# A change to a kernel

A Trainium2 kernel in Tile. Each change is traced through the code before it is run; then its result is given, and at the end why.

## The reference

~~~python
import numpy as np
import jax
import jax.numpy as jnp
def _softmax(x, axis=-1):
    return jax.nn.softmax(x, axis=axis)
def _gelu(x):
    return jax.nn.gelu(x, approximate=True)
def _silu(x):
    return jax.nn.silu(x)
def _sigmoid(x):
    return jax.nn.sigmoid(x)
def _layernorm(x, axis=-1, eps=1e-05):
    m = jnp.mean(x, axis=axis, keepdims=True)
    v = jnp.var(x, axis=axis, keepdims=True)
    return (x - m) / jnp.sqrt(v + eps)
def _scatter_add(tgt, idx, src, axis=0):
    return tgt.at[idx].add(src)
def _segment_sum(src, seg, n):
    return jax.ops.segment_sum(src, seg, n)
kernel_name = 'mk_gnn_preln_d1_gnn_r8_3d1fe4'
def setup_inputs(seed: int=0):
    np.random.seed(seed)
    _w = jnp.asarray
    def _rec_inputs():
        import jax
        import jax.numpy as jnp
        _gk = jax.random.key(seed)
        x = -0.0002117 + 1 * jax.random.normal(jax.random.fold_in(_gk, 1), (12500, 256), jnp.float32)
        src = jax.random.randint(jax.random.fold_in(_gk, 2), (200000,), 0, 12500, jnp.int32)
        dst = jax.random.randint(jax.random.fold_in(_gk, 3), (200000,), 0, 12500, jnp.int32)
        _o = jnp.argsort(dst, stable=True)
        src = src[_o]
        dst = dst[_o]
        return (x, src, dst)
    x, src, dst = _rec_inputs()
    def _L0_gnn_setup():
        import jax, jax.numpy as jnp
        import numpy as np
        N = 12500
        D = 256
        E = 37500
        BN_EPS = 1e-05
        def _batchnorm(x, gamma, beta):
            mean = jnp.mean(x, axis=0)
            var = jnp.var(x, axis=0)
            return (x - mean) * jax.lax.rsqrt(var + BN_EPS) * gamma + beta
        key = jax.random.key(seed)
        ks = jax.random.split(key, 8)
        h = jax.random.normal(ks[0], (N, D), dtype=jnp.float32)
        edge_index = jax.random.randint(ks[1], (2, E), 0, N, dtype=jnp.int64)
        W1 = jax.random.normal(ks[2], (D, 2 * D), dtype=jnp.float32) / np.sqrt(D)
        b1 = jnp.zeros((2 * D,), dtype=jnp.float32)
        g1 = jnp.ones((2 * D,), dtype=jnp.float32)
        bt1 = jnp.zeros((2 * D,), dtype=jnp.float32)
        W2 = jax.random.normal(ks[3], (2 * D, D), dtype=jnp.float32) / np.sqrt(2 * D)
        b2 = jnp.zeros((D,), dtype=jnp.float32)
        g2 = jnp.ones((D,), dtype=jnp.float32)
        bt2 = jnp.zeros((D,), dtype=jnp.float32)
        eps_gin = jnp.zeros((), dtype=jnp.float32)
        return {'h': h, 'edge_index': edge_index, 'W1': W1, 'b1': b1, 'g1': g1, 'bt1': bt1, 'W2': W2, 'b2': b2, 'g2': g2, 'bt2': bt2, 'eps_gin': eps_gin}
    _L0_gnn_all = _L0_gnn_setup()
    _L0_gnn_in = {k: v for k, v in _L0_gnn_all.items() if k in ('W1', 'b1', 'g1', 'bt1', 'W2', 'b2', 'g2', 'bt2', 'eps_gin')}
    del _L0_gnn_all
    return {'x': x, 'src': src, 'dst': dst, 'L0_gnn_W1': _L0_gnn_in['W1'], 'L0_gnn_b1': _L0_gnn_in['b1'], 'L0_gnn_g1': _L0_gnn_in['g1'], 'L0_gnn_bt1': _L0_gnn_in['bt1'], 'L0_gnn_W2': _L0_gnn_in['W2'], 'L0_gnn_b2': _L0_gnn_in['b2'], 'L0_gnn_g2': _L0_gnn_in['g2'], 'L0_gnn_bt2': _L0_gnn_in['bt2'], 'L0_gnn_eps_gin': _L0_gnn_in['eps_gin']}
def reference(x, src, dst, L0_gnn_W1, L0_gnn_b1, L0_gnn_g1, L0_gnn_bt1, L0_gnn_W2, L0_gnn_b2, L0_gnn_g2, L0_gnn_bt2, L0_gnn_eps_gin):
    import jax
    import jax.numpy as jnp
    def _L0_gnn_ref(h, edge_index, W1, b1, g1, bt1, W2, b2, g2, bt2, eps_gin):
        import jax, jax.numpy as jnp
        import numpy as np
        N = 12500
        D = 256
        E = 37500
        BN_EPS = 1e-05
        def _batchnorm(x, gamma, beta):
            mean = jnp.mean(x, axis=0)
            var = jnp.var(x, axis=0)
            return (x - mean) * jax.lax.rsqrt(var + BN_EPS) * gamma + beta
        src, dst = (edge_index[0], edge_index[1])
        agg = jax.ops.segment_sum(h[src], dst, num_segments=N)
        z = (1.0 + eps_gin) * h + agg
        t = jnp.dot(z, W1) + b1
        t = jax.nn.relu(_batchnorm(t, g1, bt1))
        conv_out = jnp.dot(t, W2) + b2
        out = jax.nn.relu(_batchnorm(conv_out + h, g2, bt2))
        return out
    edge_index = jnp.stack([src, dst])
    h = jnp.maximum(_layernorm(x, axis=-1), 0.0)
    x = x + _L0_gnn_ref(h, edge_index, L0_gnn_W1, L0_gnn_b1, L0_gnn_g1, L0_gnn_bt1, L0_gnn_W2, L0_gnn_b2, L0_gnn_g2, L0_gnn_bt2, L0_gnn_eps_gin)
    return x
_drawn_inputs = setup_inputs
def setup_inputs(seed=0):
    import zlib
    import numpy as np
    out = dict(_drawn_inputs(seed))
    spreads = {'L0_gnn_b1': (0.0, 0.8),
     'L0_gnn_g1': (1.0, 0.2),
     'L0_gnn_bt1': (0.0, 0.302),
     'L0_gnn_b2': (0.0, 0.8),
     'L0_gnn_g2': (1.0, 0.2),
     'L0_gnn_bt2': (0.0, 0.1)}
    factors = {}
    for name, (base, spread) in spreads.items():
        noise = np.random.default_rng([zlib.crc32(name.encode()), seed]).standard_normal(out[name].shape)
        drawn = base * np.exp(spread * noise) if base else spread * noise
        out[name] = jnp.asarray(drawn.astype(out[name].dtype))
    for name, factor in factors.items():
        out[name] = (out[name] * factor).astype(out[name].dtype)
    return out
~~~

## The kernel

This version passes the check below. Parts that the changes do not touch are left out, as marked.

~~~python
import functools
from contextlib import ExitStack
import concourse.bass as bass
import concourse.tile as tile
# ... lines 5 to 10 stand in the diff
OP = mybir.AluOpType
PSUM = bass.MemoryType.PSUM
DRAM = bass.MemoryType.DRAM
P = 128
R = 4
EPS = 1e-5
GT = 12
MARGIN = 64
AHEAD = 3
LEAD = 30
EARLY = 2
FRONT = 3
RING = 3
# ... lines 24 to 30 stand in the diff
GROUP = 4
GAHEAD = 3
CLOSE = 5
@with_exitstack
def kernel_body(
    ctx: ExitStack,
    tc: tile.TileContext,
    x: bass.AP,
    src: bass.AP,
    dst: bass.AP,
    w1: bass.AP,
    b1: bass.AP,
    g1: bass.AP,
    bt1: bass.AP,
    w2: bass.AP,
    b2: bass.AP,
    g2: bass.AP,
    bt2: bass.AP,
    eps_gin: bass.AP,
    out: bass.AP,
):
    nc = tc.nc
    N, D = x.shape
    E = src.shape[0]
    H = w1.shape[1]
    DC = D // P
    HC = H // P
    CH = P * R
    NCH = -(-N // CH)
    assert N % R == 0 and E // P >= LEAD * GT
    chunks = []
    for g in range(NCH):
        rows = min(CH, N - g * CH)
        chunks.append((g * CH, rows // R))
    NTILE = -(-E // P)
    full_tiles = E // P
    left = E - full_tiles * P
    NG = -(-NTILE // GT)
    assert max(LEAD, NCH) < NG - CLOSE
    STEP = -(-N * P * GT // E)
    WIDE = P + 2 * MARGIN
    NBLK = -(-max(NTILE, NG * GT) // P)
# ... lines 73 to 79 stand in the diff
        for p0, p1 in ((0, full), (full, w)):
            if p0 == p1:
                continue
            side = table[n0 + p0 * R : n0 + p1 * R, :].rearrange("(p c) d -> p c d", c=R)
            if store:
                eng.dma_start(side, sb[p0:p1])
            else:
                eng.dma_start(sb[p0:p1], side)
# ... lines 88 to 90 left out
    diagonal = nc.vector.tensor_scalar(ident, jp, 0.0, None, op0=OP.is_equal)
# ... lines 92 to 97 left out
    shift = consts.tile([P, NG], F32, name="shift")
    base = consts.tile([P, NG], F32, name="base")
# ... lines 100 to 102 left out
    srcE = consts.tile([P, EARLY * GT], I32, name="srcE")
    srcF = consts.tile([P, 1], I32, name="srcF")
    lands = [
        (consts.tile([P, LOW, D], F32, name=f"gta{k}"), consts.tile([P, GT - LOW, D], F32, name=f"gtb{k}"))
        for k in range(EARLY)
    ]
    early = [((0, LOW, a), (LOW, GT, b)) for a, b in lands]
    def slots(ga, t, n=1):
        for lo, hi, tile_ in ga:
# ... lines 112 to 114 left out
    def slot(ga, t):
        return slots(ga, t)[:, 0, :]
    def relative(to, start):
# ... lines 118 to 132 left out
    at = 0
    for _, n in vec_list:
# ... lines 135 to 137 left out
    with ExitStack() as es:
        raw = es.enter_context(tc.tile_pool(name="raw", bufs=1))
# ... lines 140 to 157 left out
        at = 0
# ... lines 159 to 204 left out
        place = raw.tile([P, NG], I32, name="place")
        nc.gpsimd.iota(place, pattern=[[STEP, NG]], base=-MARGIN, channel_multiplier=0)
# ... lines 207 to 231 left out
        for k, (v, t0, rows, n, e) in enumerate(checks):
# ... lines 233 to 243 left out
        both = raw.tile([1, 6], F32, name="both")
        nc.vector.tensor_copy(both, pc[:1, :])
        some = raw.tile([1, 1], F32, name="some")
        nc.vector.reduce_sum(some, both, axis=mybir.AxisListType.X)
# ... lines 248 to 253 left out
    def merge(st, mv, count, upto):
# ... lines 255 to 257 left out
        both = st[:, :, upto - 1, :].rearrange("p f (k s) -> p f k s", s=3)
# ... lines 259 to 287 left out
    def layernorm(ln, xt, w, ht):
# ... lines 289 to 295 left out
        rs = ln.tile([P, R], F32, name="rs")
        nc.vector.reciprocal(rs[:w], sd[:w])
        nb = ln.tile([P, R], F32, name="nb")
        nc.vector.scalar_tensor_tensor(
            nb[:w], mv[:w, :, 0], -1.0, rs[:w], op0=OP.mult, op1=OP.mult
        )
        for c in range(R):
            nc.scalar.activation(
                ht[:w, c, :], xt[:w, c, :], AF.Relu, bias=nb[:w, c : c + 1], scale=rs[:w, c : c + 1]
            )
    def fast():
        parts = []
        for n0, w in chunks:
            n = w * R
            parts.append([(c, min(P, n - c * P)) for c in range(-(-n // P))])
        def pieces(g):
            whole = sum(rows == P for _, rows in parts[g])
            yield 0, whole, P
            for c, rows in parts[g][whole:]:
                yield c, c + 1, rows
        def carry(eng, sb, table, g, store):
            n0 = chunks[g][0]
            for c0, c1, rows in pieces(g):
                if c0 == c1:
                    continue
                side = table[n0 + c0 * P : n0 + (c1 - 1) * P + rows, :].rearrange("(c p) d -> p c d", p=rows)
                if store:
                    eng.dma_start(side, sb[:rows, c0:c1, :])
                else:
                    eng.dma_start(sb[:rows, c0:c1, :], side)
        with ExitStack() as fs:
            keep = fs.enter_context(tc.tile_pool(name="keep", bufs=1))
            norm1 = [keep.tile([P, HC], F32, name=name) for name in ("sc1", "of1", "sd1", "mean1")]
            sc1, of1 = norm1[:2]
            four_of = lambda t, at: t[:, at : at + R, :].rearrange("p a b -> p (a b)").rearrange(
                "p (d n) -> p d n", d=DC
            )
            pair0 = [four_of(lands[k][1], 0) for k in range(EARLY)] + [four_of(lands[1][0], at) for at in (0, R)]
# ... lines 334 to 341 stand in the diff
                ps_i = es.enter_context(tc.tile_pool(name="ps_i", bufs=1, space=PSUM))
                ps_s = es.enter_context(tc.tile_pool(name="ps_s", bufs=2, space=PSUM))
# ... lines 344 to 349 stand in the diff
                nc.vector.tensor_copy(col, col_i)
                row = keep.tile([P, 1], F32, name="row")
                nc.vector.tensor_copy(row, row_i)
                relative(dstT, start)
                nc.vector.tensor_scalar(shift, shift, row, None, op0=OP.add)
                moments, scaled = {}, {}
                def look(v, pairs, tag, k):
                    n = 2 * pairs
                    st = sel.tile([P, n, 3], F32, name="st" + tag, bufs=3)
                    for c in reversed(range(0, n, 2)):
                        two = slots(v, c, 2)
# ... lines 361 to 365 left out
                def root(tag, k):
                    st = moments[tag, k]
                    sd = sel.tile([P, st.shape[1]], F32, name="sd" + tag, bufs=3)
                    nc.scalar.activation(sd, st[:, :, 2], AF.Sqrt, bias=epst, scale=1.0 / D)
                    moments[tag, k] = st, sd
                def scale(tag, k):
                    st, sd = moments.pop((tag, k))
                    n = st.shape[1]
                    rs = sel.tile([P, n], F32, name="rs" + tag, bufs=3)
                    nc.vector.reciprocal(rs, sd)
                    nb = sel.tile([P, n], F32, name="nb" + tag, bufs=3)
                    nc.vector.scalar_tensor_tensor(nb, st[:, :, 1], -1.0, rs, op0=OP.mult, op1=OP.mult)
                    scaled[tag, k] = rs, nb
                def relus(v, rows, to, tag, k):
                    rs, nb = scaled.pop((tag, k))
                    for c in reversed(range(rows)):
                        nc.scalar.activation(
                            slot(to, c), slot(v, c), AF.Relu, bias=nb[:, c : c + 1], scale=rs[:, c : c + 1]
                        )
# ... lines 385 to 387 left out
                class Fetcher:
                    def __init__(self, eng, kind, table, pace, begin, end, slots, tag):
                        self.eng, self.kind, self.slots, self.tag, self.begin = eng, kind, slots, tag, begin
                        self.bytes = table.rearrange("n d -> (n d)").bitcast(U8)
                        self.over, self.per = pace
                        self.rows = P * len(slots)
                        self.groups = []
                        while True:
                            g = begin + SPARE + -(-(len(self.groups) + 1) * self.over // self.per)
                            if g >= end:
                                break
                            self.groups.append(g)
                        self.tiles, self.sems, self.sent = {}, {}, 0
                    def numbers(self):
                        self.at = sel.tile([len(self.groups), self.rows], I32, name="at_" + self.tag, bufs=1)
                        for k, g in enumerate(self.groups):
                            at = (g * GT + self.slots[0]) * P
                            nc.sync.dma_start(
# ... lines 406 to 412 stand in the diff
                        while self.sent < upto:
                            self.fetch(*divmod(self.sent, self.rows))
                            self.sent += LOADS
# ... lines 416 to 432 stand in the diff
                            tc.add_to_no_dep_group(f"{self.tag}{g}", d.ins)
                    def use(self, eng, g):
# ... lines 435 to 461 stand in the diff
                    for d in range(DC):
                        ph = ps_t.tile([P, CH], F32, name="ph")
                        for c in range(len(parts[g])):
                            nc.tensor.transpose(
                                ph[:, c * P : (c + 1) * P], ht[:, c, d * P : (d + 1) * P], ident
                            )
# ... lines 468 to 474 stand in the diff
                        else:
                            nc.vector.tensor_copy(hc[:, d, :n], ph[:, :n])
                    nc.sync.dma_start(h_cols[g, :, :, :n], hc[:, :, :n])
                groups = [(t0, min(GT, NTILE - t0)) for t0 in range(0, NTILE, GT)]
                gathered = {i: early[i] for i in range(EARLY)}
# ... lines 480 to 489 stand in the diff
                        rows = left if t == full_tiles else P
                        nc.gpsimd.indirect_dma_start(
                            out=slot(ga, t - t0)[:rows], out_offset=None, in_=x if i < LEAD else h_tab,
                            in_offset=bass.IndirectOffsetOnAxis(ap=srcT[:rows, t : t + 1], axis=0),
                        )
                    gathered[i] = ga
                def span(i):
                    return STEP * i - MARGIN, STEP * i - MARGIN + WIDE
                def width(i):
                    return min(WIDE, N - span(i)[0])
                def reach(i):
                    lo, hi = span(i)
                    return range(max(lo, 0) // CH, -(-min(hi, N) // CH))
                zc, ohs, summed, zss, ats, placed, slices = {}, {}, {}, {}, {}, {}, {}
                def z_load(c):
                    n = chunks[c][1] * R
                    zc[c] = zcp.tile([P, DC, CH], F32, name="zc")
                    nc.sync.dma_start(zc[c][:, :, :n], h_cols[c, :, :, :n])
                def z_scale(c):
                    n = chunks[c][1] * R
                    nc.scalar.activation(zc[c][:, :, :n], zc[c][:, :, :n], AF.Copy, scale=gin1)
# ... lines 511 to 524 stand in the diff
                    return halves.pop()
# ... lines 526 to 532 stand in the diff
                    at = {(k + 1) * n // (len(among) + 1): work for k, work in enumerate(among)}
                    for k, j in enumerate(order):
                        if k in at:
# ... lines 536 to 544 stand in the diff
                    w = width(i)
                    off = sel.tile([P, 1], F32, name="off")
                    nc.vector.tensor_sub(off, shift[:, i : i + 1], row)
                    to = sel.tile([P, GT], F32, name="to")
                    nc.vector.tensor_scalar(to[:, :n], dstT[:, t0 : t0 + n], off, None, op0=OP.add)
                    ohs[i] = []
                    per = GT * P // w
                    for k in range(0, n, per):
                        m = min(per, n - k)
# ... lines 554 to 560 stand in the diff
                        )
                        ohs[i] += [oh[:, j, :] for j in range(m)]
                def sums_at(i, among=()):
                    t0, n = groups[i]
# ... lines 565 to 571 stand in the diff
                    for j in reversed(range(n)):
                        if n - 1 - j in at:
# ... lines 574 to 587 stand in the diff
                    nc.vector.tensor_scalar(ats[i][:, :n], col[:, :n], shift[:, i : i + 1], None, op0=OP.is_equal)
                def put(i):
                    zs, at = zss.pop(i), ats.pop(i)
                    pz = ps_z.tile([P, DC, WIDE], F32, name="pz2")
                    n = width(i)
                    for d in range(DC):
                        nc.tensor.matmul(
                            pz[:, d, :n], lhsT=zs[:, d * P : (d + 1) * P], rhs=at[:, :n], start=True, stop=True
                        )
                    placed[i] = pz
                def add(i):
                    lo, hi = span(i)
                    pz = placed.pop(i)
                    for c in reach(i):
                        a, b = max(lo, c * CH, 0), min(hi, (c + 1) * CH, N)
                        side = zc[c][:, :, a - c * CH : b - c * CH]
                        if isinstance(pz, list):
                            for d in range(DC):
                                nc.vector.tensor_add(side[:, d, :], pz[d][:, a - lo : b - lo], side[:, d, :])
                            continue
                        nc.vector.tensor_add(side, pz[:, :, a - lo : b - lo], side)
                def slice_of(c, f):
                    n = chunks[c][1] * R
                    if c == NCH - 1 and f >= 2:
                        ph = ps_z.tile([P, DC, WIDE], F32, name="pz2").rearrange("p d w -> p (d w)")
                    else:
                        ph = ps_t.tile([P, CH], F32, name="ph")
# ... lines 615 to 622 left out
                def take(c, f, copy=nc.scalar.copy):
                    n = chunks[c][1] * R
                    ph = slices.pop((c, f))
                    nc.vector.bn_stats(st1[:, f, c, :], ph[:, :n])
                    keep_t(c, f, ph, copy, nc.scalar)
# ... lines 628 to 632 left out
                def finish(c):
# ... lines 634 to 643 left out
                    for f in range(HC):
                        keep_t(c, f, slices.pop((c, f)), nc.vector.tensor_copy, nc.sync)
                def first(c):
                    return min(i for i in range(NG) if c in reach(i))
                def last(c):
                    return max(i for i in range(NG) if c in reach(i))
                for g in range(3):
                    x_chunk(g)
                for i in range(EARLY, min(AHEAD, NG)):
# ... lines 653 to 655 left out
                for k in range(2):
                    look(gathered[k], GT // 2, "g", k)
                    root("g", k)
                scale("g", 0)
                relus(gathered[0], GT, gathered[0], "g", 0)
# ... lines 661 to 663 left out
                for c in range(NCH):
                    k = min(max(first(c) - 2, c + 2), NG - CLOSE - 1)
                    loads.setdefault(k, []).append(c)
                    scales.setdefault(min(max(first(c) + 1, c + 3), NG - CLOSE), []).append(c)
                    assert c + 1 < k <= first(c) + 4 and c < LEAD - AHEAD
                added = whole = 0
# ... lines 670 to 683 stand in the diff
                    if i + 1 < LEAD:
# ... lines 685 to 701 stand in the diff
                        look(gathered[i + 2], GT // 2, "g", i + 2)
                        root("g", i + 2)
                    if i + 1 < NCH:
                        look_chunk(i + 1)
# ... lines 706 to 713 stand in the diff
                    while last(whole) < before:
                        queue += [(whole, f) for f in range(HC)]
                        whole += 1
                    taken = queue[:1]
# ... lines 718 to 724 left out
                near = NG - CLOSE - 2
                for c, f in taken:
                    take(c, f)
                put(near - 1)
                for i in range(near, NG - CLOSE):
                    spots(i)
                DIRECT = NG - 2
                for i in range(NG - CLOSE, NG + 1):
                    if i + AHEAD < NG:
                        gather(i + AHEAD)
                    hf.step(i)
                    if i == DIRECT - 1:
                        for part, place in enumerate(pair0):
                            nc.sync.dma_start(place, t_tab[part // 2, :, part % 2 * DC : part % 2 * DC + DC, :])
                    if i < DIRECT:
                        spots(i)
                    if DIRECT <= i + 1 < NG:
# ... lines 742 to 744 left out
                    if i == NG - 1:
                        assert whole == NCH - 1
                        sums_at(i)
                        merge(st1, mv1, HC, NCH - 1)
                    while near < i:
                        if near < DIRECT:
                            hold(near)
# ... lines 752 to 778 left out
            tin = fs.enter_context(tc.tile_pool(name="tin", bufs=1, reuse_waits="tile"))
# ... lines 780 to 786 left out
            both = tin.tile([P, 2, CH], F32, name="third")
# ... lines 788 to 790 left out
            late = fs.enter_context(tc.tile_pool(name="late", bufs=1, reuse_waits="tile"))
# ... lines 792 to 795 left out
            xin = fs.enter_context(tc.tile_pool(name="xin", bufs=XIN, reuse_waits="tile"))
# ... lines 797 to 809 left out
            with tc.tile_pool(name="ps_y", bufs=2, space=PSUM, reuse_waits="tile") as ps_y:
# ... lines 811 to 817 left out
                PAIRS = NCH // 2
# ... lines 819 to 861 left out
                def spread(p):
                    a1, _, b1, _ = raw(p)
# ... lines 864 to 873 left out
                def four(d, ts, n):
                    ps = one()
# ... lines 876 to 881 left out
                def sums_of(p):
                    a1, _, b1, b2 = raw(p)
# ... lines 884 to 892 left out
                ps = two("pq", 2)
# ... lines 894 to 898 left out
                ps = two("pr", 1)
# ... lines 900 to 906 left out
                for p in range(1, PAIRS - 1):
                    a, b = 2 * p, 2 * p + 1
                    a1, a2, b1, b2 = raw(p)
                    order = (3, 1) if p < PAIRS - 2 else (1, 3)
# ... lines 911 to 967 left out
                ps = two("pq", 2)
# ... lines 969 to 998 left out
            with tc.tile_pool(name="ps_o", bufs=4, space=PSUM, reuse_waits="tile") as ps_o:
# ... lines 1000 to 1011 left out
                order = [NCH - 1, *range(NCH - 1)]
# ... lines 1013 to 1015 left out
                for k, g in enumerate(order):
                    xt = xrs[g]
# ... lines 1018 to 1041 left out
                    by_four(nc.sync, xt, out, g, store=True)
    def general():
        NT = -(-(N + P + 1) // P) * P
        agg = [dram.tile([NT, D], F32, name=f"agg{k}") for k in range(COPIES)]
        with ExitStack() as gs_:
            keep = gs_.enter_context(tc.tile_pool(name="gkeep", bufs=1))
            lower = keep.tile([P, P], F32, name="lower")
            nc.vector.tensor_scalar(lower, jp, 0.0, None, op0=OP.is_le)
            spare_i = keep.tile([P, 1], I32, name="spare_i")
            nc.gpsimd.iota(spare_i, pattern=[[0, 1]], base=N, channel_multiplier=1)
# ... lines 1052 to 1054 left out
            if left:
                full = keep.tile([P, 1], F32, name="full")
                nc.vector.memset(full, float(N + P))
                nc.vector.tensor_copy(full[:left], dstT[:left, full_tiles : full_tiles + 1])
                nc.vector.tensor_copy(dstT[:, full_tiles : full_tiles + 1], full)
            nc.vector.tensor_scalar(awayT, dstT, -1.0, spare, op0=OP.mult, op1=OP.add)
            with tc.tile_pool(name="gln", bufs=3) as ln, tc.tile_pool(name="zer", bufs=1) as zp:
                ZW = 10 * D
# ... lines 1063 to 1065 left out
                tail = NT - N
                tp = max(q for q in range(1, P + 1) if tail % q == 0)
                nc.scalar.dma_start(
                    agg[0][N:NT, :].rearrange("(p c) d -> p (c d)", p=tp), zeros[:tp, : tail // tp * D]
                )
                total = NT // P * D
                for k in range(1, COPIES):
                    for z0 in range(0, total, ZW):
                        zw = min(ZW, total - z0)
                        nc.scalar.dma_start(flat[k][:, z0 : z0 + zw], zeros[:, :zw])
                for g in range(NCH):
                    w = chunks[g][1]
                    xt = ln.tile([P, R, D], F32, name="gxt")
# ... lines 1079 to 1085 stand in the diff
            with ExitStack() as es:
                ps_row = es.enter_context(tc.tile_pool(name="ps_row", bufs=2, space=PSUM))
                ps_sum = es.enter_context(tc.tile_pool(name="ps_sum", bufs=4, space=PSUM))
                gat = es.enter_context(tc.tile_pool(name="ggat", bufs=(GAHEAD + 2) * GROUP))
                sel = es.enter_context(tc.tile_pool(name="gsel", bufs=3))
                acc = es.enter_context(tc.tile_pool(name="acc", bufs=4))
                groups = [(t, min(GROUP, NTILE - t)) for t in range(0, NTILE, GROUP)]
                assert GROUP % COPIES == 0
                gathered = {}
                def gather(i):
                    t0, n = groups[i]
                    gs = []
# ... lines 1098 to 1104 stand in the diff
                    gathered[i] = gs
                def add_up(i):
                    q, n = groups[i]
                    row = ps_row.tile([P, GROUP, P], F32, name="row")
                    for j in range(n):
# ... lines 1110 to 1112 left out
                    same = sel.tile([P, GROUP, P], F32, name="same")
                    cnt = sel.tile([P, GROUP], F32, name="gcnt")
                    for j in range(n):
                        nc.vector.scalar_tensor_tensor(
                            same[:, j, :], row[:, j, :], dstT[:, q + j : q + j + 1], lower,
                            op0=OP.is_equal, op1=OP.mult, accum_out=cnt[:, j : j + 1],
                        )
                    shift = sel.tile([P, GROUP], F32, name="shift")
                    nc.vector.scalar_tensor_tensor(
                        shift[:, :n], cnt[:, :n], 1.5, awayT[:, q : q + n], op0=OP.is_gt, op1=OP.mult
                    )
                    idx = sel.tile([P, GROUP], I32, name="idx", bufs=4)
                    nc.vector.tensor_add(idx[:, :n], shift[:, :n], dstT[:, q : q + n])
                    gs = gathered.pop(i)
                    sums = []
                    for j0 in range(0, n, 2):
                        m = min(2, n - j0)
                        ps = ps_sum.tile([P, 2, D], F32, name="ps")
                        for j in range(m):
                            nc.tensor.matmul(
                                ps[:, j, :], lhsT=same[:, j0 + j, :], rhs=gs[j0 + j], start=True, stop=True
                            )
                        sm = acc.tile([P, 2, D], F32, name="sm")
                        nc.scalar.copy(sm[:, :m, :], ps[:, :m, :])
                        sums += [sm[:, j, :] for j in range(m)]
                    for j in range(n):
                        nc.gpsimd.indirect_dma_start(
                            out=agg[j % COPIES],
                            out_offset=bass.IndirectOffsetOnAxis(ap=idx[:, j : j + 1], axis=0),
# ... lines 1142 to 1149 left out
            zT = [keep.tile([P, DC, w * R], F32, name=f"zT{g}") for g, (_, w) in enumerate(chunks)]
            with tc.tile_pool(name="zin", bufs=3) as zin, tc.tile_pool(
                name="gps_z", bufs=2, space=PSUM
            ) as ps_z, tc.tile_pool(name="gps_h", bufs=4, space=PSUM) as ps_h:
                for g in range(NCH):
                    w = chunks[g][1]
                    n = w * R
                    parts = []
                    for k in range(COPIES):
                        zt = zin.tile([P, R, D], F32, name=f"zin{k}")
                        move(nc.sync, zt, agg[k], g, store=False)
                        parts.append(zt)
                    for k in range(1, COPIES):
                        nc.vector.tensor_add(parts[0][:w], parts[0][:w], parts[k][:w])
                    pz = ps_z.tile([P, DC, CH], F32, name="gpz")
                    for d in range(DC):
                        for c in range(R):
                            nc.tensor.transpose(
                                pz[:, d, c * w : (c + 1) * w], parts[0][:w, c, d * P : (d + 1) * P],
                                ident[:w, :w],
                            )
                        nc.scalar.copy(zT[g][:, d, :], pz[:, d, :n])
                    for f in range(HC):
                        ph = ps_h.tile([P, CH], F32, name="gph")
# ... lines 1174 to 1179 left out
            sc1, of1 = norm(keep, st1, mv1, HC, g1c, bt1c, b1c, "g1")
            with tc.tile_pool(name="hin", bufs=3) as hin, tc.tile_pool(name="gtsb", bufs=2) as tsb, tc.tile_pool(
                name="ps_h2", bufs=4, space=PSUM
            ) as ps_h, tc.tile_pool(name="gps_y", bufs=4, space=PSUM) as ps_y:
                for g in range(NCH):
# ... lines 1185 to 1191 stand in the diff
                        for d in range(DC):
                            nc.tensor.matmul(
                                ph[:, :n], lhsT=w1s[:, d, f * P : (f + 1) * P], rhs=zT[g][:, d, :],
                                start=(d == 0), stop=(d == DC - 1),
# ... lines 1196 to 1199 left out
                    for d in range(DC):
                        py = ps_y.tile([P, CH], F32, name="gpy")
# ... lines 1202 to 1206 left out
                        for c in range(R):
                            nc.tensor.matmul(
                                py[:, c * w : (c + 1) * w], lhsT=hh[:w, c, d * P : (d + 1) * P],
# ... lines 1210 to 1214 left out
            with tc.tile_pool(name="gxin", bufs=4) as xin, tc.tile_pool(name="gysb", bufs=3) as ysb, tc.tile_pool(
                name="gps_o", bufs=3, space=PSUM
            ) as ps_o:
                for g in range(NCH):
                    w = chunks[g][1]
                    n = w * R
                    xt = xin.tile([P, R, D], F32, name="gxr")
                    move(nc.sync, xt, x, g, store=False)
                    yr = ysb.tile([P, DC, CH], F32, name="gyr")
# ... lines 1224 to 1227 left out
                    po = ps_o.tile([P, R, D], F32, name="gpo")
# ... lines 1229 to 1265 left out
~~~

## The check

Each version is built for the chip and then run in the instruction-level simulator with its race detector on. The run must end, and the outputs must be finite and agree with the reference within bounds. A version can fail by a data race, a semaphore race, a deadlock, NaN or inf, wrong values, a read of memory that it has not written, or a refusal by the build. The simulator fills memory that was never written with NaN and refuses most reads of bytes that still belong to an earlier tile. Tile gives a tile its slot at its first write; tiles of one tag take their slots in the order in which the code first writes them, while other ready work may be reordered; a deadlock over slots is found when the kernel is built.

## Change 1, to the kernel above

~~~diff
--- before.py
+++ after.py
@@ -5,6 +5,7 @@
 from concourse import mybir
 from concourse._compat import with_exitstack
 F32 = mybir.dt.float32
+F32R = mybir.dt.float32r
 I32 = mybir.dt.int32
 U8 = mybir.dt.uint8
 AF = mybir.ActivationFunctionType
@@ -24,7 +25,6 @@
 LOW = 8
 LOADS = 16
 SP_PACE = (9, 1)
-ACT_PACE = (9, 1)
 SPARE = 7
 XIN = 1
 COPIES = 2
@@ -73,7 +73,8 @@
     PU = -(-max(NTILE, NG * GT) // NBLK)
     consts = ctx.enter_context(tc.tile_pool(name="consts", bufs=1))
     dram = ctx.enter_context(tc.tile_pool(name="dram", bufs=1, space=DRAM))
-    h_tab = dram.tile([N, D], F32, name="h_tab")
+    h_tab = dram.tile([N, 2 * D], F32, name="h_tab")
+    h_one = dram.tile([N, D], F32, name="h_one")
     def move(eng, sb, table, g, store):
         n0, w = chunks[g]
         full = w - w % 16
@@ -334,8 +335,7 @@
             h_cols = dram.tile([NCH, P, DC, CH], F32, name="h_cols")
             t_tab = dram.tile([NCH, P, HC, CH], F32, name="t_tab")
             with ExitStack() as es:
-                ln = es.enter_context(tc.tile_pool(name="ln", bufs=2))
-                ring = es.enter_context(tc.tile_pool(name="ring", bufs=RING))
+                rows_pool = es.enter_context(tc.tile_pool(name="rows", bufs=RING))
                 sel = es.enter_context(tc.tile_pool(name="sel", bufs=2))
                 zcp = es.enter_context(tc.tile_pool(name="zc", bufs=4))
                 tsp = es.enter_context(tc.tile_pool(name="ts", bufs=4))
@@ -344,6 +344,17 @@
                 ps_z = es.enter_context(tc.tile_pool(name="ps_z", bufs=2, space=PSUM))
                 ps_t = es.enter_context(tc.tile_pool(name="ps_t2", bufs=3, space=PSUM))
                 es.enter_context(tc.manual_schedule())
+                lead = [rows_pool.tile([P, 2 * GT, D], F32, name="gt") for _ in range(RING)]
+                singles = [lead[1][:, GT:, :], lead[2][:, :GT, :], lead[2][:, GT:, :]]
+                x_places = [lead[0][:, R * k : R * (k + 1), :] for k in range(4)]
+                h_places = [lead[0][:, R * k : R * (k + 1), :] for k in (4, 5)] + [lead[1][:, :R, :]]
+                col_places = [
+                    lead[1][:, R * k : R * (k + 1), :].rearrange("p c d -> p (c d)").rearrange("p (d n) -> p d n", d=DC)
+                    for k in (1, 2)
+                ]
+                def halves_of(g):
+                    place = lands[1][0] if g >= EARLY else singles[0][:, : 2 * R, :]
+                    return place.rearrange("p (c k) d -> p c k d", k=2)
                 near_pe = ps_i.tile([P, WIDE + NG], F32, name="col")
                 col, start = near_pe[:, :WIDE], near_pe[:, WIDE:]
                 nc.vector.tensor_copy(start, base)
@@ -406,7 +417,7 @@
                                 self.at[k : k + 1, :], src[at : at + self.rows].rearrange("(o e) -> o e", o=1)
                             )
                     def offsets(self):
-                        nc.vector.tensor_scalar(self.at, self.at, float(4 * D), None, op0=OP.mult)
+                        nc.vector.tensor_scalar(self.at, self.at, float(8 * D), None, op0=OP.mult)
                     def step(self, i):
                         upto = (i + 1 - self.begin) * self.rows * self.per // self.over
                         upto = min(upto - upto % LOADS, len(self.groups) * self.rows)
@@ -416,17 +427,17 @@
                     def fetch(self, k, b):
                         g = self.groups[k]
                         if b == 0:
-                            self.tiles[g] = sel.tile([P, len(self.slots), D], F32, name="one_" + self.tag, bufs=3)
+                            self.tiles[g] = sel.tile([P, len(self.slots), 2 * D], F32, name="one_" + self.tag, bufs=3)
                             self.sems[g] = tc.alloc_semaphore(f"rows_{self.tag}{k}")
                         _, at = nc.values_load_multi_w_load_instructions(
                             self.at[k : k + 1, b : b + LOADS], engines=[self.kind], min_val=0,
-                            max_val=(N - 1) * 4 * D,
+                            max_val=(N - 1) * 8 * D,
                             skip_runtime_bounds_check_because="node numbers are below N",
                         )
                         for q, v in enumerate(at, b):
                             d = self.eng.dma_start(
                                 self.tiles[g][q % P : q % P + 1, q // P, :].bitcast(U8),
-                                self.bytes[bass.ds(v, 4 * D)].rearrange("(o e) -> o e", o=1),
+                                self.bytes[bass.ds(v, 8 * D)].rearrange("(o e) -> o e", o=1),
                             )
                             d.then_inc(self.sems[g], 16)
                             tc.no_tile_sem_insts.add(d.ins.name)
@@ -435,27 +446,32 @@
                         wait = eng.wait_ge(self.sems.pop(g), 16 * self.rows)
                         tc.declare_fence(wait.ins, group=f"{self.tag}{g}")
                         return self.tiles.pop(g)
-                sp, act = mybir.EngineType.SP, mybir.EngineType.Activation
+                sp = mybir.EngineType.SP
                 hf = Fetcher(nc.sync, sp, h_tab, SP_PACE, LEAD - AHEAD + 1, NG - 1, (0,), "s")
-                af = Fetcher(nc.scalar, act, h_tab, ACT_PACE, LEAD - AHEAD + 1, NG - CLOSE, (1,), "a")
                 def alone(i):
-                    return {f.slots[0]: f for f in (hf, af) if i in f.groups}
+                    return {f.slots[0]: f for f in (hf,) if i in f.groups}
                 xts, hts, pcs = {}, {}, {}
                 def x_chunk(g):
                     if g >= NCH:
                         return
                     n = chunks[g][1] * R
-                    xts[g] = ln.tile([P, R, D], F32, name="xt", bufs=4)
+                    xts[g] = x_places[g % 4]
                     if n < CH:
                         nc.vector.memset(xts[g], 0.0)
                     carry(nc.sync, xts[g], x, g, store=False)
                 def look_chunk(g):
                     look(((0, R, xts[g]),), -(-len(parts[g]) // 2), "c", g)
                 def h_chunk(g):
-                    hts[g] = ln.tile([P, R, D], F32, name="ht", bufs=3)
-                    relus(((0, R, xts.pop(g)),), len(parts[g]), ((0, R, hts[g]),), "c", g)
-                    carry(nc.scalar, hts[g], h_tab, g, store=True)
+                    hts[g] = h_places[g % 3]
+                    n = len(parts[g])
+                    relus(((0, R, xts.pop(g)),), n, ((0, R, hts[g]),), "c", g)
+                    nc.scalar.copy(halves_of(g)[:, :n, 0, :].bitcast(F32R), hts[g][:, :n, :])
                     x_chunk(g + 3)
+                def h_halves(g):
+                    n = len(parts[g])
+                    both = halves_of(g)
+                    nc.vector.tensor_sub(both[:, :n, 1, :].bitcast(F32R), hts[g][:, :n, :], both[:, :n, 0, :])
+                    carry(nc.sync, both.rearrange("p c k d -> p c (k d)"), h_tab, g, store=True)
                 def turn(g):
                     ht = hts.pop(g)
                     pcs[g] = []
@@ -468,7 +484,7 @@
                         pcs[g].append(ph)
                 def turn_out(g):
                     n = chunks[g][1] * R
-                    hc = ln.tile([P, DC, CH], F32, name="hc")
+                    hc = col_places[g % 2]
                     for d, ph in enumerate(pcs.pop(g)):
                         if d % 2:
                             nc.scalar.copy(hc[:, d, :n], ph[:, :n])
@@ -480,10 +496,13 @@
                 def gather(i):
                     t0, n = groups[i]
                     k = i % (AHEAD + 1)
-                    if i >= LEAD + AHEAD or k > AHEAD - RING:
-                        ga = ((0, GT, ring.tile([P, GT, D], F32, name="gt")),)
+                    if i >= LEAD:
+                        pair = rows_pool.tile([P, 2 * GT, D], F32, name="gt")
+                        ga = ((0, GT, pair.rearrange("p (t k) d -> p t (k d)", k=2)),)
+                    elif k == 0 or i == LEAD - 1:
+                        ga = early[min(k, 1)]
                     else:
-                        ga = early[k]
+                        ga = ((0, GT, singles[k - 1]),)
                     for t in reversed(range(t0, t0 + n)):
                         if t - t0 in alone(i):
                             continue
@@ -511,14 +530,17 @@
                 def edges(i):
                     t0, n = groups[i]
                     ohs[i] = sel.tile([P, GT, P], F32, name="oh", bufs=FRONT + 3)
+                    oh = ohs[i][:, :n, :]
                     nc.vector.tensor_tensor(
-                        ohs[i][:, :n, :],
+                        oh.bitcast(F32R) if i >= LEAD else oh,
                         col[:, :P].unsqueeze(1).to_broadcast([P, n, P]),
                         dstT[:, t0 : t0 + n].unsqueeze(2).to_broadcast([P, n, P]),
                         op=OP.is_equal,
                     )
                 halves = []
-                def sum_place():
+                def sum_place(i):
+                    if i >= LEAD:
+                        return ps_s.tile([P, 2, D], F32, name="ps")
                     if not halves:
                         pair = ps_s.tile([P, 2, D], F32, name="ps")
                         halves.extend((pair[:, 1, :], pair[:, 0, :]))
@@ -526,7 +548,7 @@
                 def sums(i, among=()):
                     t0, n = groups[i]
                     ga, oh = gathered.pop(i), ohs.pop(i)
-                    ps = sum_place()
+                    ps = sum_place(i)
                     order = list(reversed(range(n)))
                     own = alone(i)
                     order.sort(key=lambda j: j in own)
@@ -536,9 +558,10 @@
                             at[k]()
                         rows = left if t0 + j == full_tiles else P
                         fetched = own[j].use(nc.tensor, i)[:, 0, :] if j in own else slot(ga, j)
-                        nc.tensor.matmul(
-                            ps, lhsT=oh[:rows, j, :], rhs=fetched[:rows], start=(j == order[0]), stop=(j == order[-1])
-                        )
+                        lhsT, rhs, to = oh[:rows, j, :], fetched[:rows], ps
+                        if i >= LEAD:
+                            lhsT, rhs, to = lhsT.bitcast(F32R), rhs.bitcast(F32R), ps.rearrange("p k d -> p (k d)")
+                        nc.tensor.matmul(to, lhsT=lhsT, rhs=rhs, start=(j == order[0]), stop=(j == order[-1]))
                     summed[i] = ps
                 def edges_at(i):
                     t0, n = groups[i]
@@ -554,7 +577,7 @@
                         oh = sel.tile([P, GT, P], F32, name="oh", bufs=FRONT + 3)
                         oh = oh.rearrange("p t c -> p (t c)")[:, : m * w].rearrange("p (t c) -> p t c", c=w)
                         nc.vector.tensor_tensor(
-                            oh,
+                            oh.bitcast(F32R),
                             col[:, :w].unsqueeze(1).to_broadcast([P, m, w]),
                             to[:, k : k + m].unsqueeze(2).to_broadcast([P, m, w]),
                             op=OP.is_equal,
@@ -565,7 +588,7 @@
                     assert not alone(i)
                     ga, oh, w = gathered.pop(i), ohs.pop(i), width(i)
                     if i < NG - 1:
-                        pz = [sum_place() for _ in range(DC)]
+                        pz = [ps_s.tile([P, 2, D], F32, name="ps")[:, 0, :] for _ in range(DC)]
                     else:
                         pz = [ps_z.tile([P, DC, WIDE], F32, name="pz2")[:, 0, :] for _ in range(DC)]
                     at = {k * n // (len(among) + 1): work for k, work in enumerate(among, 1)}
@@ -574,14 +597,23 @@
                             at[n - 1 - j]()
                         rows = left if t0 + j == full_tiles else P
                         for d in range(DC):
-                            nc.tensor.matmul(
-                                pz[d][:, :w], lhsT=slot(ga, j)[:rows, d * P : (d + 1) * P], rhs=oh[j][:rows],
-                                start=(j == n - 1), stop=(j == 0),
-                            )
+                            for k in range(2):
+                                at_d = k * D + d * P
+                                nc.tensor.matmul(
+                                    pz[d][:, :w], lhsT=slot(ga, j)[:rows, at_d : at_d + P].bitcast(F32R),
+                                    rhs=oh[j][:rows].bitcast(F32R),
+                                    start=(j == n - 1 and k == 0), stop=(j == 0 and k == 1),
+                                )
                     placed[i] = pz
                 def hold(i, copy=nc.scalar.copy):
                     zss[i] = sel.tile([P, D], F32, name="zs", bufs=3)
-                    copy(zss[i], summed.pop(i))
+                    ps = summed.pop(i)
+                    if i >= LEAD:
+                        nc.vector.tensor_reduce(
+                            zss[i], ps.rearrange("p k d -> p d k"), axis=mybir.AxisListType.X, op=OP.add
+                        )
+                    else:
+                        copy(zss[i], ps)
                 def spots(i):
                     ats[i] = sel.tile([P, WIDE], F32, name="at", bufs=3)
                     n = width(i)
@@ -670,14 +702,12 @@
                 for i in range(NG - CLOSE):
                     before = added
                     gather(i + AHEAD)
-                    for k, f in enumerate((hf, af)):
-                        if i == hf.begin - 8 + k:
-                            f.numbers()
-                        if i == hf.begin - 4 + k:
-                            f.offsets()
+                    if i == hf.begin - 8:
+                        hf.numbers()
+                    if i == hf.begin - 4:
+                        hf.offsets()
                     if i >= hf.begin:
                         hf.step(i)
-                    copy = nc.vector.tensor_copy if i > af.begin else nc.scalar.copy
                     if 0 < i <= NCH:
                         turn(i - 1)
                     edges(i + FRONT)
@@ -685,17 +715,19 @@
                         scale("g", i + 1)
                     if i >= 2:
                         spots(i - 2)
-                        hold(i - 2, copy)
+                        hold(i - 2)
                     if i + 1 < LEAD:
                         relus(gathered[i + 1], GT, gathered[i + 1], "g", i + 1)
                     if i < NCH:
                         scale("c", i)
                         h_chunk(i)
                     for c, f in taken:
-                        take(c, f, copy)
+                        take(c, f)
                     while added <= i - 4:
                         add(added)
                         added += 1
+                    if i < NCH:
+                        h_halves(i)
                     if 0 < i <= NCH:
                         turn_out(i - 1)
                     if i + 2 < LEAD:
@@ -706,8 +738,6 @@
                         root("c", i + 1)
                     for c in scales.get(i, ()):
                         z_scale(c)
-                    if i >= af.begin:
-                        af.step(i)
                     def puts():
                         if i >= 3:
                             put(i - 3)
@@ -1079,7 +1109,7 @@
                     move(nc.sync, xt, x, g, store=False)
                     ht = ln.tile([P, R, D], F32, name="ght")
                     layernorm(ln, xt, w, ht)
-                    move(nc.sync, ht, h_tab, g, store=True)
+                    move(nc.sync, ht, h_one, g, store=True)
                     hg = ln.tile([P, R, D], F32, name="hg")
                     nc.scalar.activation(hg[:w], ht[:w], AF.Copy, scale=gin1[:w])
                     move(nc.scalar, hg, agg[0], g, store=True)
@@ -1098,7 +1128,7 @@
                     for t in range(t0, t0 + n):
                         gt = gat.tile([P, D], F32, name="ggt")
                         nc.gpsimd.indirect_dma_start(
-                            out=gt, out_offset=None, in_=h_tab,
+                            out=gt, out_offset=None, in_=h_one,
                             in_offset=bass.IndirectOffsetOnAxis(ap=srcT[:, t : t + 1], axis=0),
                         )
                         gs.append(gt)
@@ -1185,7 +1215,7 @@
                     w = chunks[g][1]
                     n = w * R
                     hh = hin.tile([P, R, D], F32, name="hh")
-                    move(nc.sync, hh, h_tab, g, store=False)
+                    move(nc.sync, hh, h_one, g, store=False)
                     tT = tsb.tile([P, HC, CH], F32, name="gtT")
                     for f in range(HC):
                         ph = ps_h.tile([P, CH], F32, name="ph2")
~~~

### Trace

1. Hunks in order.
 - `F32R` added; `ACT_PACE` removed.
 - `h_tab` widened to [N, 2D]; `h_one` [N, D] added in DRAM.
 - Pools `ln` and `ring` replaced by `rows_pool` (tag "gt", 3 slots of [P, 24, 256]), with views `singles`, `x_places`, `h_places`, `col_places`, `halves_of`.
 - Fetcher offsets and lengths go from 4·D to 8·D; `one_s` is twice as wide; `af` is removed.
 - `x_chunk`, `h_chunk` and `turn_out` use the views; `h_halves` is new and stores on `nc.sync`.
 - `gather` has new destinations; `edges`, `sums`, `edges_at` and `sums_at` use F32R.
 - `sum_place(i)` gives a whole bank from LEAD on; `hold` reduces two halves.
 - The main loop drops `af` and `copy`; `general` uses `h_one`.

2. Constants: N=12500, D=256, CH=512, NCH=25 (last chunk 212 rows, parts 128 and 84), NTILE=1563, left=64, NG=131 (last group n=3), STEP=96, NG-CLOSE=126, DIRECT=129.

3. SBUF space. Old `ln`: xt 4·4 KiB + ht 3·4 KiB + hc 2·4 KiB = 36 KiB; old `ring` 3·12 = 36 KiB. New `rows` 3·24 = 72 KiB, the same. `one_s` goes from 3 to 6 KiB while `one_a`, 3 KiB, goes, and `at_a` goes with it. There is no growth. PSUM keeps its pools: 1+2+2+3 = 8 banks.

4. Do the views overlap? lead[0]: rows 0–15 are x_places, 16–23 are two h_places. lead[1]: 0–3 third h_place, 4–11 col_places, 12–23 singles[0]. lead[2]: singles[1] and singles[2]. They are disjoint. `halves_of` uses singles[0] rows 0–7 for g=0,1, otherwise `lands[1][0]` (8 rows, LOW=8). All are views of Tile tiles, so overlaps in time are ordered by tracking.

5. Is live data overwritten in code order? gather(2) goes to singles[1], gather(3) to singles[2], gather(4) to early[0], and gather(5), at i=2, to singles[0], after `h_halves(1)` at i=1. `halves_of(2)` writes lands[1][0] at i=2; group 1 lived there, its relus stand at i=0 and its summing belongs to trip 1 (the call itself is in left-out lines). Middle trip: gather(17) at i=14 takes singles[0], last held by group 13. Last ones: gather(28) to early[0], and gather(29), at i=26, to early[1], after `h_halves(24)` at i=24. `pair0` writes the lands only at i=128. No clobbering is seen.

6. Slots of "gt". First writes: lead[0] by `x_chunk(0)`, lead[2] by gather(2), lead[1] in trip 0 by `h_chunk(0)`. gather(30), at i=27, takes lead[0], whose last use is turn(24) at i=25. gather(31) likely takes lead[1], ending in trip 25; gather(32) lead[2], ending with group 27.
 Question: does gather(33), emitted at i=30 with slots held by 30, 31 and 32, close a cycle? It waits on GpSimd for group 30's matmuls on TensorE, which need gather(30), earlier on the same queue, and one-hots emitted earlier. Nothing those matmuls need stands behind gather(33) on GpSimd, so there is no cycle.

7. PSUM places. Groups 0–29 pop halves in pairs: 30 calls, 15 pairs, so `halves` is empty at 30. From 30 each group holds one of two banks; group i needs i-2 released, and `hold(i-2)` is in trip i. In the tail the relative place of `hold(near)` and the summing is in left-out lines. Even with the matmul emitted first, hold(124) on VectorE needs only matmuls of group 124, so TensorE merely waits. `sums_at(129)` takes two ps_s banks, freed by hold(127) and hold(128); neither needs the new sums.

8. Accumulation. `sums` writes 512 fp32, exactly one 2 KiB bank, start once and stop once. In `sums_at` each d has its own bank; start falls at j=n-1,k=0 and stop at j=0,k=1. The Trainium skill says a first matmul clears bits over the whole bank; with separate banks the interleaved d groups do not disturb one another.

9. Table contents. The copy writes `[:, :n, 0, :]`, rounded; `h_halves` subtracts `h - hi` into `[:, :n, 1, :]`; the store views [p, c, 512], matching an h_tab row hi|lo. `hts[g]` is still held then: `turn(g)` pops it at i=g+1. For g=24, n=2; x was memset to zero, so the unused partitions give finite values, and `pieces` stores only 84 rows of the second part.

10. Do reads of h_tab come after its writes? gather(30) is at i=27 and the fetcher starts at i=28; the last store is at i=24. h_tab is a Tile DRAM tile, and the dependency is traced although the fetches skip Tile's own increment. The store and the fetch now share the SP queue, where issue order proves nothing for a read after a write; the traced read-after-write is what orders them.

11. Fetch arithmetic. 12499·2048 = 25.6M exceeds 2^24, and VectorE works in fp32. The product is a 14-bit number times 2^11, so it is exact. Row bytes: 512·4 = 2048 on both sides; `max_val` is (N-1)·8·D. Groups 44, 53, …, 125 all lie below DIRECT. Each row still increments by 16 and `use` waits for 16·128 on a per-group semaphore; the `af` waits leave with `af`, and slot 1 is gathered again, since `alone` no longer names it.

12. Operands. `hold` reads one PSUM tensor, [P,256,2], reducing the inner axis to hi+lo: legal and fp32. The Activation and Vector writes to F32R go to SBUF. One-hots are written through F32R bitcasts for i>=30, and in `edges_at`. The gathered rows reach TensorE through DMA as F32 and then bitcast; no DMA has an F32R side, so none casts. Whether the builder wants an F32R producer behind a DMA is not shown, and the Trainium skill does not say. The values were rounded before the store, and moved bytes keep that. `width(130)`=84, per=18, one tile of 3 one-hots; the slice from `at_d` reaches 256+128+128=512, in bounds.

13. Values. One-hot entries are exact in any rounding; hi plus rounded lo keeps about twice the reduced mantissa, so the sums stay close to fp32. `put` stays fp32.

14. Queue cycles in early trips. ScalarE's copy for g waits for store g-1 on SP; that store waits for `tensor_sub` g-1 on VectorE, which waits for copy g-1. The chain points backwards only. x_chunk(g+3) on SP waits for relus of g-1, also behind.

15. `general` writes and reads `h_one` consistently; no printed line still names `ln` or `ring` from the fast path, `af` or the loop's `copy`. Lines 718–724 are left out.

16. Forecast: no fault is found. The riskiest access is the F32R matmul on rows brought by DMA, supported by `.bitcast(F32R)` on the copy and the subtraction before the store; next is the reuse of lead slots by gather(30)–(33), closed by the last uses at i=25 to 30. A pass is expected, with a build refusal over F32R as the main remaining risk.

Verdict before the run: it passes the check (chance of passing: 77 in 100).

### Result

The version passed the check. It also gave the right result on a Trainium2 chip.

## Why change 1 passed

A near version gave wrong values:

~~~text
output 0 (12500, 256): relative error 3.616e-02 (under 2e-2 is asked for); farthest at (109, 57): 9.440768241882324 for 3.11665678024292
~~~

From that version to this one (the hunks that bear on the fault; 7 others are left out):

~~~diff
--- before.py
+++ after.py
@@ -354,5 +353,7 @@
                     for k in (1, 2)
                 ]
-                halves_of = lands[1][0].rearrange("p (c k) d -> p c k d", k=2)
+                def halves_of(g):
+                    place = lands[1][0] if g >= EARLY else singles[0][:, : 2 * R, :]
+                    return place.rearrange("p (c k) d -> p c k d", k=2)
                 near_pe = ps_i.tile([P, WIDE + NG], F32, name="col")
                 col, start = near_pe[:, :WIDE], near_pe[:, WIDE:]
@@ -466,10 +466,11 @@
                     n = len(parts[g])
                     relus(((0, R, xts.pop(g)),), n, ((0, R, hts[g]),), "c", g)
-                    nc.scalar.copy(halves_of[:, :n, 0, :].bitcast(F32R), hts[g][:, :n, :])
+                    nc.scalar.copy(halves_of(g)[:, :n, 0, :].bitcast(F32R), hts[g][:, :n, :])
                     x_chunk(g + 3)
                 def h_halves(g):
                     n = len(parts[g])
-                    nc.vector.tensor_sub(halves_of[:, :n, 1, :].bitcast(F32R), hts[g][:, :n, :], halves_of[:, :n, 0, :])
-                    carry(nc.sync, halves_of.rearrange("p c k d -> p c (k d)"), h_tab, g, store=True)
+                    both = halves_of(g)
+                    nc.vector.tensor_sub(both[:, :n, 1, :].bitcast(F32R), hts[g][:, :n, :], both[:, :n, 0, :])
+                    carry(nc.sync, both.rearrange("p c k d -> p c (k d)"), h_tab, g, store=True)
                 def turn(g):
                     ht = hts.pop(g)
~~~

The riskiest place is where the split of a chunk into its two halves is staged during the first two trips. Group 1's gathered rows sit in `early[1]`, whose first eight slots are `lands[1][0]`. `relus(gathered[1], ...)` stands in trip 0 just before `h_chunk(0)`; the call that sums group 1 is left out, likely in trip 1. The line that keeps this right is `place = lands[1][0] if g >= EARLY else singles[0][:, : 2 * R, :]`: chunks 0 and 1 use `singles[0]`, which holds no group until `gather(5)` in trip 2.

In the near version `halves_of` was always `lands[1][0]`. `h_chunk(0)` then overwrote slots 0, 2, 4 and 6, and `h_halves(0)` slots 1, 3, 5 and 7, so eight of group 1's twelve slots held chunk halves. Those accesses are ordered, so the outcome is finite wrong values. With `STEP` 96, group 1 covers roughly nodes 96 to 191; the farthest element in the message is at row 109. The second fetcher's groups begin at 44, near node 4224, so its removal likely has no part.

The deciding rule comes from the code: where Tile's tracking orders the accesses, program order decides which value a shared place holds.

The trace in hindsight. The forecast was right. Step 5 decided it: it names `lands[1][0]` as group 1's home and follows chunk 2 into it. It never says what `singles[0]` spares chunks 0 and 1. It and step 7 rest on left-out lines for the summing calls.

Step 14 is false in "ScalarE's copy for g waits for store g-1 on SP": for g=2 the copy writes `lands[1][0]`, while store 1 reads `singles[0]`. The chain still points backwards.

Recounted and sound: the 72 KiB, the groups 44 to 125, 12499·2048, and width 84 with 18 one-hots per tile. The result settles step 12's doubt about rows brought by DMA and then bitcast to F32R: the build took them and the chip run was right.

To carry over. When a change stages new data in memory borrowed from a tile, list for the first trips which group still holds that memory and where its last read stands in program order. Ordered accesses to a reused place give wrong values without any race.
